# A change to a kernel

A Trainium2 kernel in Tile for eight cores. Each change is traced through the code before it is run; then its result is given, and at the end why.

## The inputs

From the reference program:

~~~python
kernel_name = 'mk_adj_preln_d1_adj_r2_14d646'
~~~

The reference program's inputs, by name, type and shape, before any split over the cores:

~~~text
x: bfloat16 [2048, 256]
adj: bfloat16 [2048, 2048]
L0_gnn_W1: bfloat16 [256, 64]
L0_gnn_W2: bfloat16 [64, 64]
L0_gnn_W3: bfloat16 [256, 64]
L0_gnn_U1: bfloat16 [2, 256, 256]
L0_gnn_U2: bfloat16 [2, 256, 256]
L0_gnn_U3: bfloat16 [2, 256, 256]
L0_gnn_gamma: bfloat16 [256]
L0_gnn_beta: bfloat16 [256]
~~~

## The kernel

This version passes the check below.

~~~python
import concourse.bass as bass
from concourse import mybir
F32 = mybir.dt.float32
BF16 = mybir.dt.bfloat16
I16 = mybir.dt.int16
AF = mybir.ActivationFunctionType
OP = mybir.AluOpType
N, D, DA = 2048, 256, 64
EN = mybir.EngineType
NB = 11
EPS = 1e-5
SHIFT = 41.5
TOP = 0x5D6A
FIRST = TOP - 930
CACT = (896, N)
HW_ = 386
def input_shard_spec():
    return {"x": (("core_a", "core_b", "hbm"), None)}
def kernel(tc, ins, outs):
    nc = tc.nc
    x, adj = ins["x"], ins["adj"]
    W1, W2, W3 = ins["L0_gnn_W1"], ins["L0_gnn_W2"], ins["L0_gnn_W3"]
    U1, U2, U3 = ins["L0_gnn_U1"], ins["L0_gnn_U2"], ins["L0_gnn_U3"]
    gamma, beta = ins["L0_gnn_gamma"], ins["L0_gnn_beta"]
    out = outs[0]
    V, A, T, G, SY = nc.vector, nc.scalar, nc.tensor, nc.gpsimd, nc.sync
    with (
        tc.sbuf_pool(name="sb", bufs=1) as sb,
        tc.sbuf_pool(name="wk", bufs=2) as wk,
        tc.psum_pool(name="psL", bufs=3) as psL,
        tc.psum_pool(name="psf", bufs=2) as psf,
    ):
        x_sb = sb.tile([128, 2, D], BF16, name="x_sb")
        SY.dma_start(out=x_sb[:], in_=x.rearrange("(t p) f -> p t f", p=128))
        A.preload_act_table_set("natural_log_exp_and_others")
        W3s = sb.tile([128, 2, DA], BF16, name="W3s")
        W1s = sb.tile([128, 2, DA], BF16, name="W1s")
        W2s = sb.tile([DA, DA], BF16, name="W2s")
        A.dma_start(out=W3s[:], in_=W3.rearrange("(k p) f -> p k f", p=128))
        A.dma_start(out=W1s[:], in_=W1.rearrange("(k p) f -> p k f", p=128))
        A.dma_start(out=W2s[:], in_=W2[:, :])
        pid = SY.partition_id()
        adjr = sb.tile([128, 2, N], BF16, name="adjr")
        for t in range(2):
            SY.dma_start(out=adjr[:, t, :], in_=adj[bass.ds(pid * 256 + t * 128, 128), :])
        ones = sb.tile([128, 512], BF16, name="ones")
        V.memset(ones[:], 1.0)
        epst = sb.tile([128, 1], F32, name="epst")
        V.memset(epst[:], EPS)
        ident = sb.tile([128, 128], BF16, name="ident")
        G.affine_select(
            out=ident[:], in_=ones[:, 0:128], pattern=[[-1, 128]], compare_op=OP.is_equal,
            fill=0.0, base=0, channel_multiplier=1,
        )
        posI64 = sb.tile([128, 128], BF16, name="posI64")
        V.tensor_scalar(out=posI64[:], in0=ident[:], scalar1=64.0, scalar2=None, op0=OP.mult)
        negI64 = sb.tile([128, 128], BF16, name="negI64")
        V.tensor_scalar(out=negI64[:], in0=ident[:], scalar1=-64.0, scalar2=None, op0=OP.mult)
        delta = sb.tile([128, NB, 2], F32, name="delta")
        for b in range(NB):
            G.memset(delta[:, b, 0:1], -float(1 << (b - 1)) if b else -1.0)
            G.memset(delta[:, b, 1:2], float(1 << (b - 1)) if b else 0.0)
        first_code = sb.tile([128, 1], I16, name="first_code")
        G.memset(first_code[:], FIRST)
        HB = sb.tile([128, 2, HW_], BF16, name="HB")
        HG = sb.tile([128, 8, 2, HW_], BF16, name="HG")
        VB = sb.tile([128, 2, 258], BF16, name="VB")
        VG = sb.tile([128, 8, 2, 258], BF16, name="VG")
        PG = sb.tile([128, 8, 2, 512], BF16, name="PG")
        KG = [[sb.tile([128, 8, 128], BF16, name=f"KG{s}{t}") for t in range(2)] for s in range(2)]
        OG = sb.tile([128, 8, 2, D], BF16, name="OG")
        Pown = sb.tile([128, 2, 512], BF16, name="Pown")
        oown = sb.tile([128, 2, D], BF16, name="oown")
        G.memset(HB[:, :, 384:386], 1.0)
        G.memset(VB[:, :, 256:258], 1.0)
        with tc.collective(
            replica_groups=[list(range(8))],
            shared_outs=[HG[:], VG[:], PG[:], OG[:]] + [KG[s][t][t * 64 : t * 64 + 64] for s in range(2) for t in range(2)],
            sems=9,
        ) as cc:
            sK00, sK01, sH, sP, sK10, sK11, sV, sO0, sO1 = cc.sems
            def send(dst, src, sem, pat):
                inc = cc.remote_dma_broadcast_einops(dst, src, remote_sem=sem, repeat=pat)
                cc.wait_inc(sem, inc, acquire=[dst])
            def rstd_of(mv, name):
                n = mv.shape[1]
                ln = wk.tile([128, n], F32, name=f"ln{name}")
                A.activation(out=ln[:], in_=mv[:, :, 1], func=AF.Ln, bias=epst[:], scale=1.0)
                r = wk.tile([128, n], F32, name=f"rstd{name}")
                A.activation(out=r[:], in_=ln[:], func=AF.Exp, scale=-0.5)
                return r
            order = tc.manual_schedule(engines={EN.PE, EN.DVE, EN.Activation, EN.Pool})
            order.__enter__()
            warm = psL.tile([128, 512], F32, name="L", tag="L")
            for n in range(8):
                T.matmul(out=warm[:], lhsT=ones[:, 0:128], rhs=ones[:], start=True, stop=True)
            st = wk.tile([128, 2, 6], F32, name="stx")
            mv = wk.tile([128, 2, 2], F32, name="mvx")
            xn = sb.tile([128, 2, D], BF16, name="xn")
            hT = sb.tile([128, 2, D], BF16, name="hT")
            Kown = [sb.tile([128, 128], BF16, name=f"Kown{s}") for s in range(2)]
            def send_keys(s, t, sem):
                hs = slice(t * 64, t * 64 + 64)
                send(KG[s][t][hs], Kown[s][hs, :], sem, "R p f -> S p R f")
            rstd, pt = [None] * 2, [None] * 2
            for t in range(2):
                V.bn_stats(out=st[:, t, :], in_=x_sb[:, t, :])
                V.bn_aggr(out=mv[:, t, :], in_=st[:, t, :])
                rstd[t] = rstd_of(mv[:, t : t + 1, :], f"x{t}")
            for t in range(2):
                V.tensor_scalar(out=xn[:, t, :], in0=x_sb[:, t, :], scalar1=mv[:, t, 0:1], scalar2=rstd[t][:],
                                op0=OP.subtract, op1=OP.mult)
                pt[t] = psf.tile([128, 2, 128], BF16, name="f", tag="f")
                for k in range(2):
                    T.transpose(out=pt[t][:, k, :], in_=xn[:, t, k * 128 : k * 128 + 128], identity=ident[:])
            for t in range(2):
                if t == 0:
                    V.tensor_scalar(out=hT[:, :, 0:128], in0=pt[t][:], scalar1=0.0, scalar2=None, op0=OP.max)
                else:
                    A.activation(out=hT[:, :, 128:256], in_=pt[t][:], func=AF.Relu)
            ST = sb.tile([128, 16, 256], BF16, name="ST")
            def transpose_adj(t, g, copy, pool=psf, tag="f"):
                pt = pool.tile([128, 4, 128], BF16, name=tag, tag=tag)
                for a in range(4):
                    T.transpose(out=pt[:, a, :], in_=adjr[:, t, (g * 4 + a) * 128 : (g * 4 + a) * 128 + 128], identity=ident[:])
                copy(out=ST[:, g * 4 : g * 4 + 4, t * 128 : t * 128 + 128], in_=pt[:])
            for t, copy in enumerate((V.tensor_copy, A.copy)):
                kp = psf.tile([128, 128], F32, name="f", tag="f")
                for k in range(2):
                    T.matmul(out=kp[t * 64 : t * 64 + 64, :], lhsT=W3s[:, k, :], rhs=hT[:, k, t * 128 : t * 128 + 128],
                             start=(k == 0), stop=(k == 1))
                copy(out=Kown[0][t * 64 : t * 64 + 64, :], in_=kp[t * 64 : t * 64 + 64, :])
                send_keys(0, t, (sK00, sK01)[t])
            qp = psL.tile([64, 256], F32, name="L", tag="L")
            for k in range(2):
                T.matmul(out=qp[:], lhsT=W1s[:, k, :], rhs=hT[:, k, :], start=(k == 0), stop=(k == 1))
            q1 = sb.tile([64, 256], BF16, name="q1")
            A.copy(out=q1[:], in_=qp[:])
            transpose_adj(0, 0, V.tensor_copy)
            V.tensor_scalar(out=HB[:, :, 0:256], in0=xn[:], scalar1=0.0, scalar2=None, op0=OP.max)
            qp2 = psL.tile([128, 256], F32, name="L", tag="L")
            for c in range(2):
                T.matmul(out=qp2[c * 64 : c * 64 + 64, :], lhsT=W2s[:], rhs=q1[:], start=True, stop=True)
            Q = [sb.tile([128, 256], BF16, name=f"Q{s}") for s in range(2)]
            A.copy(out=Q[0][:], in_=qp2[:])
            transpose_adj(0, 1, A.copy, psL, "L")
            transpose_adj(0, 2, V.tensor_copy)
            pr = psL.tile([128, 2, 2, 64], BF16, name="L", tag="L")
            T.transpose(out=pr[:, 0, :, :].rearrange("p a b -> p (a b)"), in_=Kown[0][:], identity=ident[:])
            for t in range(2):
                T.transpose(out=pr[:, 1, t, :], in_=Q[0][0:64, t * 128 : t * 128 + 128], identity=ident[0:64, 0:64])
            for q in range(2):
                V.tensor_copy(out=HB[:, :, 256 + q * 64 : 320 + q * 64], in_=pr[:, q, :, :])
            send(HG[:], HB[:], sH, "R p t f -> S p R t f")
            transpose_adj(0, 3, V.tensor_copy)
            adjc = sb.tile([128, 16, 256], BF16, name="adjc")
            G.tensor_copy(out=adjc[0:1, 0, 0:1], in_=KG[0][0][0:1, 0, 0:1])
            gate = SY.dma_start(out=adjc[:], in_=adj[:, bass.ds(pid * 256, 256)].rearrange("(j p) f -> p j f", p=128))
            Ucat = sb.tile([128, 2, 1024], BF16, name="Ucat")
            U3s = sb.tile([128, 2, 2, D], BF16, name="U3s")
            gam = sb.tile([128, D], BF16, name="gam")
            bet = sb.tile([128, D], BF16, name="bet")
            with tc.issue_after(gate.ins):
                for s in range(2):
                    for u, U in enumerate((U1, U2)):
                        SY.dma_start(
                            out=Ucat[:, :, s * 512 + u * 256 : s * 512 + u * 256 + 256],
                            in_=U[s].rearrange("(k p) f -> p k f", p=128),
                        )
                    SY.dma_start(out=U3s[:, :, s, :], in_=U3[s].rearrange("(k p) f -> p k f", p=128))
                SY.dma_start(out=gam[:], in_=gamma[None, :].broadcast_to([128, D]))
                SY.dma_start(out=bet[:], in_=beta[None, :].broadcast_to([128, D]))
            class Row:
                def __init__(r, s, it):
                    r.s, r.it, r.nm, r.L, r.bias = s, it, f"{s}{it}", {}, {}
                    r.neg = wk.tile([128, 2], F32, name=f"neg{it}")
                    r.ca = CACT[it]
                def logits(r, c):
                    t = r.L[c] = psL.tile([128, 2, 512], F32, name="L", tag="L")
                    for q in range(2):
                        T.matmul(out=t[:, q, :],
                                 lhsT=Q[r.s][c * 64 : c * 64 + 64, r.it * 128 : r.it * 128 + 128],
                                 rhs=KG[r.s][c][c * 64 : c * 64 + 64, q * 4 : q * 4 + 4, :].rearrange("p a b -> p (a b)"),
                                 start=True, stop=True)
                def rowmax(r, c):
                    neg = r.neg[:, c : c + 1]
                    V.tensor_reduce(out=neg, in_=r.L[c][:].rearrange("p a b -> p (a b)"), axis=mybir.AxisListType.X,
                                    op=OP.max, negate=True)
                    r.bias[c] = wk.tile([128, 1], F32, name=f"bias{c}{r.it}")
                    if c == 0:
                        V.tensor_scalar(out=r.bias[0][:], in0=neg, scalar1=SHIFT, scalar2=None, op0=OP.add)
                    else:
                        V.tensor_scalar(out=r.bias[1][:], in0=neg, scalar1=SHIFT, scalar2=r.bias[0][:], op0=OP.add, op1=OP.min)
                def exp(r, c):
                    if c == 0:
                        r.P = wk.tile([128, N], BF16, name=f"P{r.it}")
                        r.S = wk.tile([128, 3], F32, name=f"S{r.it}")
                        cuts = [0, 1024] if r.ca == N else [0, r.ca, 1024]
                    else:
                        cuts = [1024, N]
                        r.fac = wk.tile([128, 1], F32, name=f"fac{r.it}")
                        A.activation(out=r.fac[:], in_=r.bias[0][:], func=AF.Exp, bias=r.bias[1][:], scale=-1.0)
                    L = r.L[c][:].rearrange("p a b -> p (a b)")
                    for n, (lo, hi) in enumerate(zip(cuts, cuts[1:])):
                        A.activation(out=r.P[:, lo:hi], in_=L[:, lo - c * 1024 : hi - c * 1024], func=AF.Exp, bias=r.bias[c][:],
                                     scale=1.0, accum_out=r.S[:, c * 2 + n : c * 2 + n + 1])
                def rescale(r):
                    V.tensor_scalar(out=r.P[:, 0:1024], in0=r.P[:, 0:1024], scalar1=r.fac[:], scalar2=None, op0=OP.mult)
                    n = 1 if r.ca == N else 2
                    G.tensor_scalar(out=r.S[:, 0:n], in0=r.S[:, 0:n], scalar1=r.fac[:], scalar2=None, op0=OP.mult)
                def start(r):
                    r.code, r.t = first_code[:], first_code[:].bitcast(BF16)
                def constant(r):
                    S = r.S
                    tot = wk.tile([128, 1], F32, name=f"tot{r.it}")
                    r.init = wk.tile([128, 1], F32, name=f"init{r.it}")
                    if r.ca == N:
                        V.tensor_scalar(out=r.init[:], in0=S[:, 0:1], scalar1=S[:, 2:3], scalar2=6.4, op0=OP.add, op1=OP.mult)
                    else:
                        V.tensor_scalar(out=tot[:], in0=S[:, 1:2], scalar1=S[:, 2:3], scalar2=-57.6, op0=OP.add, op1=OP.mult)
                        V.scalar_tensor_tensor(out=r.init[:], in0=S[:, 0:1], scalar=6.4, in1=tot[:], op0=OP.mult, op1=OP.add)
                def bounds(r, b):
                    r.ab = wk.tile([128, 2], F32, name=f"ab{r.it}")
                    G.tensor_tensor(out=r.ab[:], in0=r.code.broadcast_to([128, 2]), in1=delta[:, b, :], op=OP.add)
                def relu(r):
                    r.g = wk.tile([128, 1], F32, name=f"g{r.it}")
                    ju = wk.tile([128, r.ca], BF16, name=f"ju{r.it}")
                    A.activation(out=ju[:], in_=r.P[:, 0 : r.ca], func=AF.Relu, bias=r.t, scale=-1.0, accum_out=r.g[:])
                def u(r):
                    r.f = psf.tile([128, 64], F32, name="f", tag="f")
                    if r.ca < N:
                        u = wk.tile([128, N - r.ca], BF16, name=f"u{r.it}")
                        V.tensor_scalar(out=u[:], in0=r.P[:, r.ca : N], scalar1=r.t, scalar2=None, op0=OP.max)
                        for c in range((N - r.ca) // 64):
                            T.matmul(out=r.f[:], lhsT=posI64[:], rhs=u[:, c * 64 : c * 64 + 64], start=(c == 0), stop=False)
                def v(r, q=0, nq=1):
                    if q == 0:
                        r.vt = wk.tile([128, N], BF16, name=f"v{r.it}")
                    w = N // nq
                    sl = slice(q * w, q * w + w)
                    V.tensor_scalar(out=r.vt[:, sl], in0=r.P[:, sl], scalar1=r.t, scalar2=r.t, op0=OP.is_lt, op1=OP.mult)
                    for c in range(q * w // 64, (q + 1) * w // 64):
                        T.matmul(out=r.f[:], lhsT=negI64[:], rhs=r.vt[:, c * 64 : c * 64 + 64],
                                 start=(r.ca == N and c == 0), stop=(c == 31))
                def red(r):
                    jr = wk.tile([128, 64], BF16, name=f"jr{r.it}")
                    r.d = wk.tile([128, 1], F32, name=f"d{r.it}")
                    V.tensor_scalar(out=jr[:], in0=r.f[:], scalar1=r.g[:], scalar2=r.init[:], op0=OP.add, op1=OP.add, accum_out=r.d[:])
                def clip(r, last=False):
                    nxt = wk.tile([128, 1], I16, name=f"code{r.it}")
                    if r.it == 0 or last:
                        V.scalar_tensor_tensor(out=nxt[:], in0=r.d[:], scalar=r.ab[:, 1:2], in1=r.ab[:, 0:1], op0=OP.min, op1=OP.max)
                    else:
                        G.tensor_scalar(out=nxt[:], in0=r.d[:], scalar1=r.ab[:, 1:2], scalar2=r.ab[:, 0:1], op0=OP.min, op1=OP.max)
                    r.code, r.t = nxt[:], nxt[:].bitcast(BF16)
                def mask(r, q, nq):
                    if q == 0:
                        r.m = wk.tile([128, N], BF16, name="m")
                        r.wT = sb.tile([128, 16, 128], BF16, name=f"wT{r.nm}")
                        r.pt = {}
                    w = N // nq
                    sl = slice(q * w, q * w + w)
                    V.tensor_scalar(out=r.m[:, sl], in0=r.P[:, sl], scalar1=r.t, scalar2=None, op0=OP.is_ge)
                def keep(r, g, ng, e=V):
                    w = N // ng
                    sl = slice(g * w, g * w + w)
                    e.tensor_tensor(out=r.m[:, sl], in0=r.m[:, sl], in1=r.P[:, sl], op=OP.mult)
                def turn(r, g, ng):
                    n = 16 // ng
                    pt = r.pt[g] = psL.tile([128, n, 128], BF16, name="L", tag="L")
                    for a in range(n):
                        T.transpose(out=pt[:, a, :], in_=r.m[:, (g * n + a) * 128 : (g * n + a) * 128 + 128], identity=ident[:])
                def store(r, g, ng, copy):
                    n = 16 // ng
                    copy(out=r.wT[:, g * n : g * n + n, :], in_=r.pt[g][:])
                def apply(r, acc, rhs, g):
                    for jt in range(g * 4, g * 4 + 4):
                        T.matmul(out=acc[:], lhsT=r.wT[:, jt, :], rhs=rhs(jt), start=(jt == 0), stop=(jt == 15))
            fill = []
            late = {V: [], A: [], G: []}
            def flush(e):
                work, late[e] = late[e], []
                for w in work:
                    w()
            def use(budget):
                while fill and budget > 0:
                    cost, work = fill.pop(0)
                    work()
                    budget -= cost
            def drain():
                while fill:
                    use(0.1)
                    flush(A)
                    flush(V)
                    flush(G)
            def search(a, b, per_round, first):
                for k in range(NB):
                    a.bounds(NB - 1 - k)
                    a.relu()
                    if k:
                        flush(A)
                    a.u()
                    if k == 0:
                        b.exp(1)
                    a.v(0, 2)
                    if k == 0:
                        b.rescale()
                    if k >= 1:
                        b.red()
                        b.clip()
                        flush(G)
                    a.v(1, 2)
                    flush(V)
                    if k == 0:
                        a.constant()
                        b.start()
                    b.bounds(NB - 1 - k)
                    b.relu()
                    b.u()
                    b.v()
                    use(first if k < 2 else per_round)
                    if k == 0:
                        b.constant()
                    a.red()
                    a.clip()
                flush(A)
                flush(V)
                flush(G)
                a.mask(0, 1)
                use(0.5)
                a.keep(3, 4, G)
                b.red()
                a.keep(0, 4)
                a.turn(0, 4)
                b.clip(True)
                a.keep(1, 4)
                use(0.2)
                a.turn(1, 4)
                a.keep(2, 4)
                a.turn(2, 4)
                use(0.2)
                a.turn(3, 4)
                for g in range(4):
                    a.store(g, 4, A.copy)
                for q in range(2):
                    b.mask(q, 2)
                    if q == 0:
                        b.keep(1, 4, G)
                        b.keep(0, 4)
                    else:
                        b.keep(2, 4)
                        b.keep(3, 4)
            def close(a, b, apply):
                for g in range(4):
                    apply(a, g)
                    b.turn(g, 4)
                b.store(0, 4, A.copy)
                b.store(1, 4, A.copy)
                b.store(2, 4, A.copy)
            rc = sb.tile([128, 2, 2], F32, name="rc")
            def sums(q, src, t):
                def work():
                    if t == 0:
                        acc["sum"] = psL.tile([128, 2], F32, name="L", tag="L")
                    sc = acc["sum"]
                    for jt in range(16):
                        T.matmul(out=sc[:, t : t + 1], lhsT=src[:, jt, t * 128 : t * 128 + 128],
                                 rhs=ones[:, 0:1], start=(jt == 0), stop=(jt == 15))
                    if t == 1:
                        late[A].append(lambda: A.copy(out=rc[:, q, :], in_=sc[:]))
                        if q == 1:
                            late[A].append(lambda: late[V].append(inverse))
                return work
            def inverse():
                V.tensor_scalar(out=rc[:], in0=rc[:], scalar1=1.0, scalar2=1e-12, op0=OP.add, op1=OP.max)
                V.reciprocal(out=rc[:], in_=rc[:])
            def begin(a, b, hooks):
                a.logits(0)
                hooks[0]()
                a.logits(1)
                hooks[1]()
                b.logits(0)
                hooks[2]()
                a.rowmax(0)
                a.exp(0)
                hooks[3]()
                b.logits(1)
                a.rowmax(1)
                a.exp(1)
                hooks[4]()
                b.rowmax(0)
                b.exp(0)
                hooks[5]()
                a.rescale()
                b.rowmax(1)
                a.start()
            Y = sb.tile([128, 2, D], F32, name="Y")
            base = [HB[:, t, 0:256] for t in range(2)]
            def add_part(t, psum, scale):
                part = wk.tile([128, D], F32, name="part", tag="part", bufs=4)
                if scale is None:
                    A.copy(out=part[:], in_=psum)
                else:
                    A.mul(out=part[:], in_=psum, mul=scale)
                def add():
                    G.tensor_tensor(out=Y[:, t, :], in0=base[t], in1=part[:], op=OP.add)
                    base[t] = Y[:, t, :]
                late[G].append(add)
            GT = sb.tile([128, 2, 256], BF16, name="GT")
            acc = {}
            def gt(k, n, pool, tag):
                def work():
                    if n == 0:
                        acc[k] = pool.tile([128, 256], F32, name=tag, tag=tag)
                    gp = acc[k]
                    if n < 8:
                        for jt in range(n * 2, n * 2 + 2):
                            T.matmul(out=gp[:], lhsT=HG[:, jt // 2, jt % 2, k * 128 : k * 128 + 128], rhs=ST[:, jt, :],
                                     start=(jt == 0), stop=False)
                        return
                    for t in range(2):
                        T.matmul(out=gp[:, t * 128 : t * 128 + 128], lhsT=HB[:, t, k * 128 : k * 128 + 128], rhs=ident[:],
                                 start=False, stop=(t == 1))
                    late[A].append(lambda: A.copy(out=GT[:, k, :], in_=gp[:]))
                return work
            def prod(t, half, pool=psL, tag="L"):
                def work():
                    pp = pool.tile([128, 512], F32, name=tag, tag=tag)
                    for k in range(2):
                        T.matmul(out=pp[:], lhsT=GT[:, k, t * 128 : t * 128 + 128],
                                 rhs=Ucat[:, k, half * 512 : half * 512 + 512], start=(k == 0), stop=(k == 1))
                    if pool is psf:
                        evac(pp)
                    else:
                        late[A].append(lambda: evac(pp))
                def evac(pp):
                    for q in range(2):
                        if half:
                            A.mul(out=Pown[:, t, q * 256 : q * 256 + 256], in_=pp[:, q * 256 : q * 256 + 256], mul=rc[:, q, t : t + 1])
                        else:
                            add_part(t, pp[:, q * 256 : q * 256 + 256], rc[:, q, t : t + 1])
                return work
            rows = [Row(0, 0), Row(0, 1)]
            a, b = rows
            def adj_late(g):
                return lambda: transpose_adj(1, g, A.copy)
            idle = lambda: None
            begin(a, b, (adj_late(0), adj_late(1), idle, adj_late(2), adj_late(3), idle))
            for n in range(5):
                gt(0, n, psL, "L")()
            for k in range(2):
                for n in range(0 if k else 5, 9):
                    fill.append((0.27, gt(k, n, psL, "L")))
            for q, src in enumerate((ST, adjc)):
                for t in range(2):
                    fill.append((0.27 + 10 * q * t, sums(q, src, t)))
            for t in range(2):
                fill.append((0.53, prod(t, 1)))
            KK = sb.tile([128, 2, 2, 64], BF16, name="KK")
            rden = sb.tile([128, 2], F32, name="rden")
            KQ = {}
            def kq(r, *gs):
                if 0 in gs:
                    KQ[r.it] = psf.tile([128, 129], F32, name="f", tag="f")
                for g in gs:
                    r.apply(KQ[r.it], lambda jt: HG[:, jt % 8, jt // 8, 256:385], g)
            def kq_recip(r):
                V.reciprocal(out=rden[:, r.it : r.it + 1], in_=KQ[r.it][:, 128:129])
            def kq_scale(r, *engines):
                it, acc_ = r.it, KQ[r.it]
                for q, e in enumerate(engines):
                    src, dst, by = acc_[:, q * 64 : q * 64 + 64], KK[:, it, q, :], rden[:, it : it + 1]
                    if e is A:
                        A.mul(out=dst, in_=src, mul=by)
                    else:
                        V.tensor_scalar(out=dst, in0=src, scalar1=by, scalar2=None, op0=OP.mult)
            def kq_turn(r):
                it = r.it
                hs = slice(it * 64, it * 64 + 64)
                pk = psf.tile([128, 2, 128], BF16, name="f", tag="f")
                T.transpose(out=pk[hs, 0, :], in_=KK[:, it, 0, :], identity=ident[:])
                V.tensor_copy(out=Kown[1][hs, :], in_=pk[hs, 0, :])
                send_keys(1, it, (sK10, sK11)[it])
                for c in range(2):
                    T.transpose(out=pk[c * 64 : c * 64 + 64, 1, :], in_=KK[:, it, 1, :], identity=ident[:])
                A.copy(out=Q[1][:, it * 128 : it * 128 + 128], in_=pk[:, 1, :])
            XT = sb.tile([128, 2, 2, 128], BF16, name="XT")
            XA = {}
            def xa_part(r, g, pool, tag):
                it = r.it
                if g == 0:
                    XA[it] = pool.tile([128, 2, 128], F32, name=tag, tag=tag)
                k = g // 2
                for jt in range(g % 2 * 8, g % 2 * 8 + 8):
                    T.matmul(out=XA[it][:, k, :], lhsT=HG[:, jt % 8, jt // 8, k * 128 : k * 128 + 128],
                             rhs=r.wT[:, jt, :], start=(jt == 0), stop=(jt == 15))
            def xa_store(r):
                A.copy(out=XT[:, r.it, :, :], in_=XA[r.it][:])
            def prod_v(r, pool, tag):
                it = r.it
                vp = pool.tile([128, 512], F32, name=tag, tag=tag)
                for k in range(2):
                    T.matmul(out=vp[:], lhsT=XT[:, it, k, :], rhs=U3s[:, k, :, :].rearrange("p a b -> p (a b)"),
                             start=(k == 0), stop=(k == 1))
                def evac():
                    A.mul(out=VB[:, it, 0:256], in_=vp[:, 256:512], mul=rden[:, it : it + 1])
                    if it == 1:
                        send(VG[:], VB[:], sV, "R p t f -> S p R t f")
                    add_part(it, vp[:, 0:256], rden[:, it : it + 1])
                if pool is psf:
                    evac()
                else:
                    late[A].append(evac)
            search(a, b, 0.53, 0.8)
            drain()
            close(a, b, kq)
            kq_recip(a)
            kq_scale(a, A, A)
            b.store(3, 4, V.tensor_copy)
            kq(b, 0, 1)
            kq_turn(a)
            kq(b, 2, 3)
            kq_recip(b)
            kq_scale(b, V, A)
            kq_turn(b)
            send(PG[:], Pown[:], sP, "R p t f -> S p R t f")
            xa_part(a, 0, psf, "f")
            prev, rows = rows, [Row(1, 0), Row(1, 1)]
            a, b = rows
            def xa_parts(r, *gs):
                def work():
                    for g in gs:
                        xa_part(r, g, psf, "f")
                return work
            def xa_rest():
                xa_store(prev[0])
                xa_parts(prev[1], 0, 1, 2, 3)()
            def second(t, jt):
                def work():
                    if jt == 0:
                        acc[t] = psL.tile([128, 512], F32, name="L", tag="L")
                    zp = acc[t]
                    T.matmul(out=zp[:], lhsT=ST[:, jt, t * 128 : t * 128 + 128], rhs=PG[:, jt // 2, jt % 2, :],
                             start=(jt == 0), stop=(jt == 15))
                    if jt == 15:
                        late[A].append(lambda: evac(zp))
                def evac(zp):
                    for q in range(2):
                        add_part(t, zp[:, q * 256 : q * 256 + 256], rc[:, q, t : t + 1])
                return work
            def own(t, q):
                def add():
                    part = wk.tile([128, D], F32, name="part", tag="part", bufs=4)
                    G.tensor_scalar(out=part[:], in0=Pown[:, t, q * 256 : q * 256 + 256], scalar1=rc[:, q, t : t + 1],
                                    scalar2=None, op0=OP.mult)
                    G.tensor_tensor(out=Y[:, t, :], in0=base[t], in1=part[:], op=OP.add)
                    base[t] = Y[:, t, :]
                return lambda: late[G].append(add)
            for jt in range(16):
                fill.append((0.27, second(0, jt)))
            for t in range(2):
                fill.append((0.53, prod(t, 0)))
            for t in range(2):
                for q in range(2):
                    fill.append((0.0, own(t, q)))
                    for jt in range(4):
                        fill.append((0.27, second(1, (t * 2 + q) * 4 + jt)))
            for r in prev:
                fill.insert(16 + r.it, (0.53, lambda r=r: prod_v(r, psL, "L")))
            begin(a, b, (xa_parts(prev[0], 1), idle, xa_parts(prev[0], 2), idle, lambda: (xa_parts(prev[0], 3)(), xa_rest()),
                         lambda: xa_store(prev[1])))
            use(2.0)
            xb = sb.tile([128, 2, D], F32, name="xb")
            for t in range(2):
                G.tensor_tensor(out=xb[:, t, :], in0=x_sb[:, t, :], in1=bet[:], op=OP.add)
            def finish(r):
                it = r.it
                av = AV[it]
                rd = wk.tile([128, 1], F32, name="rd")
                V.reciprocal(out=rd[:], in_=av[:, 256:257])
                Y2 = r.Y2 = wk.tile([128, D], F32, name="Y2")
                V.scalar_tensor_tensor(out=Y2[:], in0=av[:, 0:256], scalar=rd[:], in1=Y[:, it, :], op0=OP.mult, op1=OP.add)
                sty = wk.tile([128, 1, 6], F32, name="sty")
                r.mv = wk.tile([128, 1, 2], F32, name="mvy")
                V.bn_stats(out=sty[:, 0, :], in_=Y2[:])
                V.bn_aggr(out=r.mv[:, 0, :], in_=sty[:, 0, :])
                r.rs = rstd_of(r.mv, "y")
            def emit(r):
                it = r.it
                yn = wk.tile([128, D], F32, name="yn")
                V.scalar_tensor_tensor(out=yn[:], in0=r.Y2[:], scalar=r.mv[:, 0, 0:1], in1=gam[:], op0=OP.subtract, op1=OP.mult)
                V.scalar_tensor_tensor(out=oown[:, it, :], in0=yn[:], scalar=r.rs[:], in1=xb[:, it, :], op0=OP.mult, op1=OP.add)
                send(OG[:, :, it, :], oown[:, it, :], (sO0, sO1)[it], "R p f -> S p R f")
            AV = {}
            def av(r, *gs):
                if 0 in gs:
                    AV[r.it] = psf.tile([128, 257], F32, name="f", tag="f")
                for g in gs:
                    r.apply(AV[r.it], lambda jt: VG[:, jt % 8, jt // 8, 0:257], g)
            search(a, b, 0.53, 0.8)
            drain()
            close(a, b, av)
            b.store(3, 4, A.copy)
            av(b, 0, 1, 2, 3)
            finish(a)
            emit(a)
            finish(b)
            emit(b)
            order.__exit__(None, None, None)
        for t in range(2):
            for q, e in enumerate((SY, A)):
                e.dma_start(out=out[q * 1024 : q * 1024 + 1024, :].rearrange("(r t p) f -> p r t f", r=4, t=2)[:, :, t, :],
                            in_=OG[:, q * 4 : q * 4 + 4, t, :])
~~~

## The check

Each version is built for the chip and then run in the instruction-level simulator with its race detector on. The run must end, and the outputs must be finite and agree with the reference within bounds. A version can fail by a data race, a semaphore race, a deadlock, NaN or inf, wrong values, a read of memory that it has not written, or a refusal by the build. The simulator fills memory that was never written with NaN and refuses most reads of bytes that still belong to an earlier tile. Tile gives a tile its slot at its first write; tiles of one tag take their slots in the order in which the code first writes them, while other ready work may be reordered; a deadlock over slots is found when the kernel is built. The race detector takes semaphore waits and drains, with what follows from them, as order. Queue order serves between TensorE's matmuls and transposes, except in the row-tile case below; on another engine it does not order a compute instruction's write after an earlier compute instruction's read, whatever the distance. It also counts as data races, when nothing orders them, two engines on one PSUM bank and 32-partition quadrant, reads included; two matmuls from different row tiles of one tiling mode into one bank and quadrant; and two Pool instructions in which different Q7 cores both read or both write the same 16 partitions, the cores being counted from each operand's start partition. A wait on an engine's compute instruction covers its earlier compute instructions. Most reads of SBUF or PSUM bytes last written under another tensor's name are refused, padding included.

## Change 1, to the kernel above

~~~diff
--- before.py
+++ after.py
@@ -12,8 +12,8 @@
 SHIFT = 41.5
 TOP = 0x5D6A
 FIRST = TOP - 930
-CACT = (896, N)
-HW_ = 386
+CACT = (1024, N)
+HW_ = 130
 def input_shard_spec():
     return {"x": (("core_a", "core_b", "hbm"), None)}
 def kernel(tc, ins, outs):
@@ -62,8 +62,10 @@
             G.memset(delta[:, b, 1:2], float(1 << (b - 1)) if b else 0.0)
         first_code = sb.tile([128, 1], I16, name="first_code")
         G.memset(first_code[:], FIRST)
-        HB = sb.tile([128, 2, HW_], BF16, name="HB")
-        HG = sb.tile([128, 8, 2, HW_], BF16, name="HG")
+        HB = sb.tile([128, 2, D], BF16, name="HB")
+        HG = sb.tile([128, 8, 2, D], BF16, name="HG")
+        RB = sb.tile([128, 2, HW_], BF16, name="RB")
+        RG = sb.tile([128, 8, 2, HW_], BF16, name="RG")
         VB = sb.tile([128, 2, 258], BF16, name="VB")
         VG = sb.tile([128, 8, 2, 258], BF16, name="VG")
         PG = sb.tile([128, 8, 2, 512], BF16, name="PG")
@@ -71,14 +73,14 @@
         OG = sb.tile([128, 8, 2, D], BF16, name="OG")
         Pown = sb.tile([128, 2, 512], BF16, name="Pown")
         oown = sb.tile([128, 2, D], BF16, name="oown")
-        G.memset(HB[:, :, 384:386], 1.0)
+        G.memset(RB[:, :, 128:130], 1.0)
         G.memset(VB[:, :, 256:258], 1.0)
         with tc.collective(
             replica_groups=[list(range(8))],
-            shared_outs=[HG[:], VG[:], PG[:], OG[:]] + [KG[s][t][t * 64 : t * 64 + 64] for s in range(2) for t in range(2)],
-            sems=9,
+            shared_outs=[HG[:], RG[:], VG[:], PG[:], OG[:]] + [KG[s][t][t * 64 : t * 64 + 64] for s in range(2) for t in range(2)],
+            sems=10,
         ) as cc:
-            sK00, sK01, sH, sP, sK10, sK11, sV, sO0, sO1 = cc.sems
+            sK00, sK01, sH, sR, sP, sK10, sK11, sV, sO0, sO1 = cc.sems
             def send(dst, src, sem, pat):
                 inc = cc.remote_dma_broadcast_einops(dst, src, remote_sem=sem, repeat=pat)
                 cc.wait_inc(sem, inc, acquire=[dst])
@@ -124,6 +126,7 @@
                 for a in range(4):
                     T.transpose(out=pt[:, a, :], in_=adjr[:, t, (g * 4 + a) * 128 : (g * 4 + a) * 128 + 128], identity=ident[:])
                 copy(out=ST[:, g * 4 : g * 4 + 4, t * 128 : t * 128 + 128], in_=pt[:])
+            G.tensor_scalar(out=HB[:], in0=xn[:], scalar1=0.0, scalar2=None, op0=OP.max)
             for t, copy in enumerate((V.tensor_copy, A.copy)):
                 kp = psf.tile([128, 128], F32, name="f", tag="f")
                 for k in range(2):
@@ -131,13 +134,13 @@
                              start=(k == 0), stop=(k == 1))
                 copy(out=Kown[0][t * 64 : t * 64 + 64, :], in_=kp[t * 64 : t * 64 + 64, :])
                 send_keys(0, t, (sK00, sK01)[t])
+            send(HG[:], HB[:], sH, "R p t f -> S p R t f")
             qp = psL.tile([64, 256], F32, name="L", tag="L")
             for k in range(2):
                 T.matmul(out=qp[:], lhsT=W1s[:, k, :], rhs=hT[:, k, :], start=(k == 0), stop=(k == 1))
             q1 = sb.tile([64, 256], BF16, name="q1")
             A.copy(out=q1[:], in_=qp[:])
             transpose_adj(0, 0, V.tensor_copy)
-            V.tensor_scalar(out=HB[:, :, 0:256], in0=xn[:], scalar1=0.0, scalar2=None, op0=OP.max)
             qp2 = psL.tile([128, 256], F32, name="L", tag="L")
             for c in range(2):
                 T.matmul(out=qp2[c * 64 : c * 64 + 64, :], lhsT=W2s[:], rhs=q1[:], start=True, stop=True)
@@ -150,8 +153,8 @@
             for t in range(2):
                 T.transpose(out=pr[:, 1, t, :], in_=Q[0][0:64, t * 128 : t * 128 + 128], identity=ident[0:64, 0:64])
             for q in range(2):
-                V.tensor_copy(out=HB[:, :, 256 + q * 64 : 320 + q * 64], in_=pr[:, q, :, :])
-            send(HG[:], HB[:], sH, "R p t f -> S p R t f")
+                V.tensor_copy(out=RB[:, :, q * 64 : 64 + q * 64], in_=pr[:, q, :, :])
+            send(RG[:], RB[:], sR, "R p t f -> S p R t f")
             transpose_adj(0, 3, V.tensor_copy)
             adjc = sb.tile([128, 16, 256], BF16, name="adjc")
             G.tensor_copy(out=adjc[0:1, 0, 0:1], in_=KG[0][0][0:1, 0, 0:1])
@@ -194,30 +197,26 @@
                 def exp(r, c):
                     if c == 0:
                         r.P = wk.tile([128, N], BF16, name=f"P{r.it}")
-                        r.S = wk.tile([128, 3], F32, name=f"S{r.it}")
-                        cuts = [0, 1024] if r.ca == N else [0, r.ca, 1024]
+                        r.S = wk.tile([128, 2], F32, name=f"S{r.it}")
                     else:
-                        cuts = [1024, N]
                         r.fac = wk.tile([128, 1], F32, name=f"fac{r.it}")
                         A.activation(out=r.fac[:], in_=r.bias[0][:], func=AF.Exp, bias=r.bias[1][:], scale=-1.0)
                     L = r.L[c][:].rearrange("p a b -> p (a b)")
-                    for n, (lo, hi) in enumerate(zip(cuts, cuts[1:])):
-                        A.activation(out=r.P[:, lo:hi], in_=L[:, lo - c * 1024 : hi - c * 1024], func=AF.Exp, bias=r.bias[c][:],
-                                     scale=1.0, accum_out=r.S[:, c * 2 + n : c * 2 + n + 1])
+                    A.activation(out=r.P[:, c * 1024 : c * 1024 + 1024], in_=L, func=AF.Exp, bias=r.bias[c][:], scale=1.0,
+                                 accum_out=r.S[:, c : c + 1])
                 def rescale(r):
                     V.tensor_scalar(out=r.P[:, 0:1024], in0=r.P[:, 0:1024], scalar1=r.fac[:], scalar2=None, op0=OP.mult)
-                    n = 1 if r.ca == N else 2
-                    G.tensor_scalar(out=r.S[:, 0:n], in0=r.S[:, 0:n], scalar1=r.fac[:], scalar2=None, op0=OP.mult)
+                    G.tensor_scalar(out=r.S[:, 0:1], in0=r.S[:, 0:1], scalar1=r.fac[:], scalar2=None, op0=OP.mult)
                 def start(r):
                     r.code, r.t = first_code[:], first_code[:].bitcast(BF16)
                 def constant(r):
                     S = r.S
-                    tot = wk.tile([128, 1], F32, name=f"tot{r.it}")
                     r.init = wk.tile([128, 1], F32, name=f"init{r.it}")
                     if r.ca == N:
-                        V.tensor_scalar(out=r.init[:], in0=S[:, 0:1], scalar1=S[:, 2:3], scalar2=6.4, op0=OP.add, op1=OP.mult)
+                        V.tensor_scalar(out=r.init[:], in0=S[:, 0:1], scalar1=S[:, 1:2], scalar2=6.4, op0=OP.add, op1=OP.mult)
                     else:
-                        V.tensor_scalar(out=tot[:], in0=S[:, 1:2], scalar1=S[:, 2:3], scalar2=-57.6, op0=OP.add, op1=OP.mult)
+                        tot = wk.tile([128, 1], F32, name=f"tot{r.it}")
+                        V.tensor_scalar(out=tot[:], in0=S[:, 1:2], scalar1=-57.6, scalar2=None, op0=OP.mult)
                         V.scalar_tensor_tensor(out=r.init[:], in0=S[:, 0:1], scalar=6.4, in1=tot[:], op0=OP.mult, op1=OP.add)
                 def bounds(r, b):
                     r.ab = wk.tile([128, 2], F32, name=f"ab{r.it}")
@@ -288,12 +287,10 @@
                     work()
                     budget -= cost
             def drain():
-                while fill:
-                    use(0.1)
-                    flush(A)
-                    flush(V)
-                    flush(G)
-            def search(a, b, per_round, first):
+                use(1e9)
+                for e in (A, V, G):
+                    flush(e)
+            def search(a, b, budget):
                 for k in range(NB):
                     a.bounds(NB - 1 - k)
                     a.relu()
@@ -302,6 +299,7 @@
                     a.u()
                     if k == 0:
                         b.exp(1)
+                        flush(A)
                     a.v(0, 2)
                     if k == 0:
                         b.rescale()
@@ -318,7 +316,7 @@
                     b.relu()
                     b.u()
                     b.v()
-                    use(first if k < 2 else per_round)
+                    use(budget[k])
                     if k == 0:
                         b.constant()
                     a.red()
@@ -395,13 +393,10 @@
                 b.rowmax(1)
                 a.start()
             Y = sb.tile([128, 2, D], F32, name="Y")
-            base = [HB[:, t, 0:256] for t in range(2)]
+            base = [HB[:, t, :] for t in range(2)]
             def add_part(t, psum, scale):
                 part = wk.tile([128, D], F32, name="part", tag="part", bufs=4)
-                if scale is None:
-                    A.copy(out=part[:], in_=psum)
-                else:
-                    A.mul(out=part[:], in_=psum, mul=scale)
+                V.tensor_scalar(out=part[:], in0=psum, scalar1=scale, scalar2=None, op0=OP.mult)
                 def add():
                     G.tensor_tensor(out=Y[:, t, :], in0=base[t], in1=part[:], op=OP.add)
                     base[t] = Y[:, t, :]
@@ -429,33 +424,57 @@
                     for k in range(2):
                         T.matmul(out=pp[:], lhsT=GT[:, k, t * 128 : t * 128 + 128],
                                  rhs=Ucat[:, k, half * 512 : half * 512 + 512], start=(k == 0), stop=(k == 1))
-                    if pool is psf:
-                        evac(pp)
-                    else:
-                        late[A].append(lambda: evac(pp))
+                    late[V].append(lambda: evac(pp))
                 def evac(pp):
                     for q in range(2):
                         if half:
-                            A.mul(out=Pown[:, t, q * 256 : q * 256 + 256], in_=pp[:, q * 256 : q * 256 + 256], mul=rc[:, q, t : t + 1])
+                            V.tensor_scalar(out=Pown[:, t, q * 256 : q * 256 + 256], in0=pp[:, q * 256 : q * 256 + 256],
+                                            scalar1=rc[:, q, t : t + 1], scalar2=None, op0=OP.mult)
                         else:
                             add_part(t, pp[:, q * 256 : q * 256 + 256], rc[:, q, t : t + 1])
+                    if half and t:
+                        send(PG[:], Pown[:], sP, "R p t f -> S p R t f")
                 return work
             rows = [Row(0, 0), Row(0, 1)]
             a, b = rows
             def adj_late(g):
                 return lambda: transpose_adj(1, g, A.copy)
             idle = lambda: None
-            begin(a, b, (adj_late(0), adj_late(1), idle, adj_late(2), adj_late(3), idle))
-            for n in range(5):
-                gt(0, n, psL, "L")()
-            for k in range(2):
-                for n in range(0 if k else 5, 9):
-                    fill.append((0.27, gt(k, n, psL, "L")))
+            begin(a, b, (lambda: (adj_late(0)(), adj_late(1)()), idle, idle, adj_late(2), adj_late(3), idle))
+            for n in range(9):
+                gt(0, n, psf, "f")()
+            for n in range(3):
+                fill.append((0.27, gt(1, n, psL, "L")))
             for q, src in enumerate((ST, adjc)):
                 for t in range(2):
                     fill.append((0.27 + 10 * q * t, sums(q, src, t)))
+            for n in range(3, 9):
+                fill.append((0.27, gt(1, n, psL, "L")))
             for t in range(2):
                 fill.append((0.53, prod(t, 1)))
+            def second(t, jt):
+                def work():
+                    if jt == 0:
+                        acc[t] = psL.tile([128, 512], F32, name="L", tag="L")
+                    zp = acc[t]
+                    T.matmul(out=zp[:], lhsT=ST[:, jt, t * 128 : t * 128 + 128], rhs=PG[:, jt // 2, jt % 2, :],
+                             start=(jt == 0), stop=(jt == 15))
+                    if jt == 15:
+                        late[V].append(lambda: evac(zp))
+                def evac(zp):
+                    for q in range(2):
+                        add_part(t, zp[:, q * 256 : q * 256 + 256], rc[:, q, t : t + 1])
+                return work
+            def own(t, q):
+                def add():
+                    part = wk.tile([128, D], F32, name="part", tag="part", bufs=4)
+                    G.tensor_scalar(out=part[:], in0=Pown[:, t, q * 256 : q * 256 + 256], scalar1=rc[:, q, t : t + 1],
+                                    scalar2=None, op0=OP.mult)
+                    G.tensor_tensor(out=Y[:, t, :], in0=base[t], in1=part[:], op=OP.add)
+                    base[t] = Y[:, t, :]
+                return lambda: late[G].append(add)
+            for jt in range(16):
+                fill.append((0.27, second(0, jt)))
             KK = sb.tile([128, 2, 2, 64], BF16, name="KK")
             rden = sb.tile([128, 2], F32, name="rden")
             KQ = {}
@@ -463,7 +482,7 @@
                 if 0 in gs:
                     KQ[r.it] = psf.tile([128, 129], F32, name="f", tag="f")
                 for g in gs:
-                    r.apply(KQ[r.it], lambda jt: HG[:, jt % 8, jt // 8, 256:385], g)
+                    r.apply(KQ[r.it], lambda jt: RG[:, jt % 8, jt // 8, 0:129], g)
             def kq_recip(r):
                 V.reciprocal(out=rden[:, r.it : r.it + 1], in_=KQ[r.it][:, 128:129])
             def kq_scale(r, *engines):
@@ -477,13 +496,14 @@
             def kq_turn(r):
                 it = r.it
                 hs = slice(it * 64, it * 64 + 64)
-                pk = psf.tile([128, 2, 128], BF16, name="f", tag="f")
-                T.transpose(out=pk[hs, 0, :], in_=KK[:, it, 0, :], identity=ident[:])
-                V.tensor_copy(out=Kown[1][hs, :], in_=pk[hs, 0, :])
+                pk = psL.tile([128, 128], BF16, name="L", tag="L")
+                T.transpose(out=pk[hs, :], in_=KK[:, it, 0, :], identity=ident[:])
+                V.tensor_copy(out=Kown[1][hs, :], in_=pk[hs, :])
                 send_keys(1, it, (sK10, sK11)[it])
+                pq = psL.tile([128, 128], BF16, name="L", tag="L")
                 for c in range(2):
-                    T.transpose(out=pk[c * 64 : c * 64 + 64, 1, :], in_=KK[:, it, 1, :], identity=ident[:])
-                A.copy(out=Q[1][:, it * 128 : it * 128 + 128], in_=pk[:, 1, :])
+                    T.transpose(out=pq[c * 64 : c * 64 + 64, :], in_=KK[:, it, 1, :], identity=ident[:])
+                A.copy(out=Q[1][:, it * 128 : it * 128 + 128], in_=pq[:])
             XT = sb.tile([128, 2, 2, 128], BF16, name="XT")
             XA = {}
             def xa_part(r, g, pool, tag):
@@ -506,12 +526,9 @@
                     A.mul(out=VB[:, it, 0:256], in_=vp[:, 256:512], mul=rden[:, it : it + 1])
                     if it == 1:
                         send(VG[:], VB[:], sV, "R p t f -> S p R t f")
-                    add_part(it, vp[:, 0:256], rden[:, it : it + 1])
-                if pool is psf:
-                    evac()
-                else:
-                    late[A].append(evac)
-            search(a, b, 0.53, 0.8)
+                    late[V].append(lambda: add_part(it, vp[:, 0:256], rden[:, it : it + 1]))
+                late[A].append(evac)
+            search(a, b, (0.8, 1.07, 0.8, 0.8, 1.0, 0, 0, 0.8, 1.07, 1.07, 1.07))
             drain()
             close(a, b, kq)
             kq_recip(a)
@@ -520,11 +537,11 @@
             kq(b, 0, 1)
             kq_turn(a)
             kq(b, 2, 3)
+            xa_part(a, 0, psf, "f")
             kq_recip(b)
             kq_scale(b, V, A)
             kq_turn(b)
-            send(PG[:], Pown[:], sP, "R p t f -> S p R t f")
-            xa_part(a, 0, psf, "f")
+            xa_part(a, 1, psf, "f")
             prev, rows = rows, [Row(1, 0), Row(1, 1)]
             a, b = rows
             def xa_parts(r, *gs):
@@ -532,32 +549,8 @@
                     for g in gs:
                         xa_part(r, g, psf, "f")
                 return work
-            def xa_rest():
-                xa_store(prev[0])
-                xa_parts(prev[1], 0, 1, 2, 3)()
-            def second(t, jt):
-                def work():
-                    if jt == 0:
-                        acc[t] = psL.tile([128, 512], F32, name="L", tag="L")
-                    zp = acc[t]
-                    T.matmul(out=zp[:], lhsT=ST[:, jt, t * 128 : t * 128 + 128], rhs=PG[:, jt // 2, jt % 2, :],
-                             start=(jt == 0), stop=(jt == 15))
-                    if jt == 15:
-                        late[A].append(lambda: evac(zp))
-                def evac(zp):
-                    for q in range(2):
-                        add_part(t, zp[:, q * 256 : q * 256 + 256], rc[:, q, t : t + 1])
-                return work
-            def own(t, q):
-                def add():
-                    part = wk.tile([128, D], F32, name="part", tag="part", bufs=4)
-                    G.tensor_scalar(out=part[:], in0=Pown[:, t, q * 256 : q * 256 + 256], scalar1=rc[:, q, t : t + 1],
-                                    scalar2=None, op0=OP.mult)
-                    G.tensor_tensor(out=Y[:, t, :], in0=base[t], in1=part[:], op=OP.add)
-                    base[t] = Y[:, t, :]
-                return lambda: late[G].append(add)
-            for jt in range(16):
-                fill.append((0.27, second(0, jt)))
+            for r in prev:
+                fill.append((0.53, lambda r=r: prod_v(r, psL, "L")))
             for t in range(2):
                 fill.append((0.53, prod(t, 0)))
             for t in range(2):
@@ -565,11 +558,8 @@
                     fill.append((0.0, own(t, q)))
                     for jt in range(4):
                         fill.append((0.27, second(1, (t * 2 + q) * 4 + jt)))
-            for r in prev:
-                fill.insert(16 + r.it, (0.53, lambda r=r: prod_v(r, psL, "L")))
-            begin(a, b, (xa_parts(prev[0], 1), idle, xa_parts(prev[0], 2), idle, lambda: (xa_parts(prev[0], 3)(), xa_rest()),
+            begin(a, b, (xa_parts(prev[0], 2), idle, xa_parts(prev[0], 3), lambda: xa_store(prev[0]), xa_parts(prev[1], 0, 1, 2, 3),
                          lambda: xa_store(prev[1])))
-            use(2.0)
             xb = sb.tile([128, 2, D], F32, name="xb")
             for t in range(2):
                 G.tensor_tensor(out=xb[:, t, :], in0=x_sb[:, t, :], in1=bet[:], op=OP.add)
@@ -597,7 +587,7 @@
                     AV[r.it] = psf.tile([128, 257], F32, name="f", tag="f")
                 for g in gs:
                     r.apply(AV[r.it], lambda jt: VG[:, jt % 8, jt // 8, 0:257], g)
-            search(a, b, 0.53, 0.8)
+            search(a, b, (0.6,) * 11)
             drain()
             close(a, b, av)
             b.store(3, 4, A.copy)
~~~

### Trace

1. Hunks in order.
 - CACT[0] 896→1024, HW_ 386→130.
 - HB/HG narrow to D; new RB/RG carry 130 columns.
 - The ones memset moves to RB; `shared_outs` gains RG; `sems` 9→10, with sR.
 - HB's relu moves from V to G and is sent earlier; RB is sent with sR.
 - `exp`: one activation per half; S has 2 columns; `rescale` and `constant` follow.
 - `drain` becomes one pass; `search` takes a budget tuple and flushes A at k=0.
 - `add_part` and `prod` evacuate on V; PG is sent from `prod`'s evac.
 - gt(0) goes to psf; fill is reordered; `second`/`own` move up.
 - `kq` reads RG; `kq_turn` uses two psL tiles; `prod_v` defers.
 - xa parts and hooks are reordered; `use(2.0)` is removed.

2. Split buffers. RB columns 0..63 and 64..127 come from `V.tensor_copy(out=RB[:, :, q * 64 : 64 + q * 64]`, and 128:130 from the memset. `RG[..., 0:129]` therefore ends on a ones column. HG readers use k*128 to k*128+128 with k<2, inside 256. Are HB bytes written before `send(HG...)`? Yes: `G.tensor_scalar(out=HB[:], in0=xn[:]` covers all 512 columns and stands after both xn writes. Operands are SBUF, so GpSimd's lack of PSUM access does not matter. 256+130=386, so the space stays the same; ju grows 256 B per buffer and u shrinks as much.

3. Arithmetic. Old row 0 used 6.4·S[0:896) − 57.6·(rest). New S[:,0] covers 0..1023 and ca=1024, so relu covers those columns, and u covers 1024..2047 with 16 matmuls of 64. `tot` is −57.6·S1, then 6.4·S0+tot. Row 1 uses 6.4·(S0+S1). Rescaling touches S0 alone, the half computed with bias[0]. Every S column is written before `constant`: consistent.

4. First search, fill by hand.
 - k=0 (0.8): gt(1,0..2).
 - k=1 (1.07): three sums at 0.27 leave 0.26, so the 10.27 one also runs.
 - k=2: flush(A) copies rc and queues `inverse`, which V runs in that round's flush(V); then gt(1,3..5).
 - k=3: gt(1,6..8) queues the GT copy.
 - k=4: flush(A) writes GT[:,1]; then prod(0,1) and prod(1,1) (0.53+0.53 against 1.0).
 - k=5: flush(V) runs both evacs and sends PG; budget 0 at k=5 and 6.
 - k=7: second(0,0..2); k=8..10: four each, through jt=14. jt=15 is left to drain.
 The tuple has 11 entries. Is any reader traced before its writer? GT precedes prod, rc's inverse precedes the evac, and the PG send (k=5) precedes its first read (k=7). None is early.

5. psL slots, three of two banks each. k=1 holds gt1, sum0, sum1: exactly three, with b's logits consumed by `b.exp(1)` at k=0. The sums leave in k=2's flush, gt1 at k=4, then two prods until k=5. From k=7 zp is held through the turns. Can `a.turn(2)` get a slot? zp, turn0 and turn1 fill three; turn2 waits for `a.store(0, 4, A.copy)`, an ACT copy needing only turn0, on which no later PE work is waited for. turn3 waits for store1 likewise. Slots come from a free pool, so zp does not have to be next. Then drain emits second(0,15), whose V evac frees zp before b.turn(3) could need it. No cycle.

6. psf slots, two. begin uses adj0, adj1, adj2, adj3, each freed by an ACT copy issued with it. gt(0,·) takes adj2's slot, a.f takes adj3's. b.f is first written in `b.v` and needs gt0's slot. Does the GT copy come early enough? `b.exp(1)` is followed by the new `flush(A)`, before b.v; that line closes it. gt0's matmuls need HG and ST only, and the four adj copies are ahead of it.
 Later: KQ[a], KQ[b], XA[0] (KQ[a] already read by `kq_recip(a)` and `kq_scale(a, A, A)`), XA[1] (KQ[b] read by kq_scale(b)), then a.f after `xa_store(prev[0])`. Each reader is written before the successor's first write.

7. kq_turn. pk and pq are separate psL tiles, so V's and A's reads fall in different banks. The two pq transposes write partitions 0..63 and 64..127 from one row span (all 128 input partitions): they differ in column tile. The Trainium skill's PSUM page allows different column tiles in one bank at once and forbids different row tiles; these are the former. Q[1] is read from the full pq, whose halves are both written.

8. Accumulation bits. sums writes two columns of one bank, with start at each t; the second start clears bits after the first group is complete. XA's two k groups also run one after the other, and gt's last two matmuls use start=False on columns already written. By the PSUM page's `first_mm` rule no open group loses its bits.

9. Second search.
 - k=0 (0.6): prod_v(0), then prod_v(1), as 0.07 remains.
 - k=1: flush(A) writes VB and sends VG; the queued V add_parts run in the same round's flush(V) and free vp. Then prod(0,0), prod(1,0).
 - k=2: flush(G) does two adds; flush(V) writes four parts; then own(0,0) and three seconds.
 - k=7: second(1,15); its evac is at k=8, its G adds at k=9.
 "part" has 4 buffers: at k=2 the two earlier parts are released by G before V needs them. At k=3 G does four adds ahead of own's part, so the slot is free on that queue. No stall.

10. One-pass drain. `use(1e9)`, then A, V, G: second(0,15) queues V evac, V queues G adds, G runs last. Chains go A→V→G only, so nothing is stranded. `acc[0]` and `acc[1]` are shared by gt and second, but gt is finished before k=7 and the late lambdas capture gp or zp locally.

11. V operands: `add_part` and `prod` read one PSUM tensor plus a [128,1] fp32 scalar and write SBUF, legal for VectorE; scale is never None. The PG send reads Pown after both V writes; own only reads it. sR is its own semaphore, incremented by one send only. The internals of `remote_dma_broadcast_einops` are not printed; each send keeps its form.

12. Weighing: no fault was followed to a failure. The riskiest new access is gt(0) in psf beside a.f and b.f; the added `flush(A)` after `b.exp(1)` closes it. Next is zp held across the turns, closed by the ACT stores. The forecast is a pass, with residual doubt about unseen collective internals.

Verdict before the run: it passes the check (chance of passing: 78 in 100).

### Result

The version passed the check.

## Why change 1 passed

A near version read memory that it had not written, or went out of bounds:

~~~text
concourse.bass_interp.WorkerFailure: Worker process crashed during simulation: 1 (exit code 1), 2 (exit code 1), 3 (exit code 1), 4 (exit code 1), 5 (exit code 1), 6 (exit code 1), 7 (exit code 1), 8 (exit code 1)
Worker 1 raised RuntimeError: Attempt to read data for sbuf tensor PG_161 (id: 24) accessed memory that's uninitialized
(The other workers' errors are in this exception's `raised`, and on stderr.)
~~~

From that version to this one (the hunks that bear on the fault; 5 others are left out):

~~~diff
--- before.py
+++ after.py
@@ -430,14 +425,14 @@
                         T.matmul(out=pp[:], lhsT=GT[:, k, t * 128 : t * 128 + 128],
                                  rhs=Ucat[:, k, half * 512 : half * 512 + 512], start=(k == 0), stop=(k == 1))
-                    if pool is psf:
-                        evac(pp)
-                    else:
-                        late[A].append(lambda: evac(pp))
+                    late[V].append(lambda: evac(pp))
                 def evac(pp):
                     for q in range(2):
                         if half:
-                            A.mul(out=Pown[:, t, q * 256 : q * 256 + 256], in_=pp[:, q * 256 : q * 256 + 256], mul=rc[:, q, t : t + 1])
+                            V.tensor_scalar(out=Pown[:, t, q * 256 : q * 256 + 256], in0=pp[:, q * 256 : q * 256 + 256],
+                                            scalar1=rc[:, q, t : t + 1], scalar2=None, op0=OP.mult)
                         else:
                             add_part(t, pp[:, q * 256 : q * 256 + 256], rc[:, q, t : t + 1])
+                    if half and t:
+                        send(PG[:], Pown[:], sP, "R p t f -> S p R t f")
                 return work
             rows = [Row(0, 0), Row(0, 1)]
@@ -449,15 +444,13 @@
             for n in range(9):
                 gt(0, n, psf, "f")()
-            for n in range(9):
+            for n in range(3):
                 fill.append((0.27, gt(1, n, psL, "L")))
             for q, src in enumerate((ST, adjc)):
                 for t in range(2):
                     fill.append((0.27 + 10 * q * t, sums(q, src, t)))
+            for n in range(3, 9):
+                fill.append((0.27, gt(1, n, psL, "L")))
             for t in range(2):
                 fill.append((0.53, prod(t, 1)))
-            fill.append((0.0, lambda: late[A].append(lambda: late[G].append(
-                lambda: send(PG[:], Pown[:], sP, "R p t f -> S p R t f")))))
-            for t in range(2):
-                fill.append((0.53, prod(t, 0)))
             def second(t, jt):
                 def work():
@@ -534,10 +527,7 @@
                     if it == 1:
                         send(VG[:], VB[:], sV, "R p t f -> S p R t f")
-                    add_part(it, vp[:, 0:256], rden[:, it : it + 1])
-                if pool is psf:
-                    evac()
-                else:
-                    late[A].append(evac)
-            search(a, b, (0.8, 0.8, 0.8, 0.8, 0.8, 0.53, 0.53, 1.07, 1.07, 1.07, 1.07))
+                    late[V].append(lambda: add_part(it, vp[:, 0:256], rden[:, it : it + 1]))
+                late[A].append(evac)
+            search(a, b, (0.8, 1.07, 0.8, 0.8, 1.0, 0, 0, 0.8, 1.07, 1.07, 1.07))
             drain()
             close(a, b, kq)
~~~

The change could most easily have broken the order between PG's push and its first read. By the settled rule, `cc.wait_inc` only declares a count; later accesses of `acquire=[dst]` wait for it, and accesses written before it do not. So a matmul reading PG that is written before the `send` waits for nothing.

The near version queued the send as its own fill entry, deferred through `late[A]` and then `late[G]`. With its budgets, k=0..2 take nine `gt(1,n)`, k=3 three sums, k=4 the 10.27 one, k=5 and k=6 one `prod(t, 1)` each. At k=7, 1.07 pays for the send entry (0.0) and two `prod(t, 0)` (1.06). The 0.01 left satisfies `budget > 0`, so `second(0, 0)` is issued too. The deferred send comes only in round k=8. PG was still unwritten, as the message says: "PG_161 ... uninitialized".

In the passing version, `if half and t: send(PG[:], ...)` stands in prod's evac. `prod(1, 1)` is taken at k=4, and `flush(V)` runs its evac at k=5. Budgets of 0 at k=5 and k=6 keep `second(0, 0)` until k=7. It therefore follows the send and waits for sP.

On a chip. No chip run of this version is shown, and a pass in the simulator leaves that open.

The trace in hindsight. Step 4 ends on a false count. After round k=10, the `use(0.5)` behind `a.mask(0, 1)` takes `second(0, 15)`, so that matmul is not left to `drain`, as steps 5 and 10 also assume. Only its V evac waits for `drain`, so zp is still held through the turns and step 5's conclusion stands. Step 6 says that gt0's matmuls need HG and ST only, but `gt(0, 8)` also reads HB and ident, both written earlier. The rest of step 4 decided it: it walks the budgets, puts the PG send at k=5 and the first PG read at k=7, and these recount correctly. The same walk with the near version's tuple and fill order puts `second(0, 0)` at k=7 ahead of its send at k=8. Step 12 ranked the psf slot of gt(0) as the riskiest access, whereas the near run failed at PG's order. The pass settles the slot doubts of steps 5 and 6 and the part buffers of step 9. Step 11 rested on the unprinted `remote_dma_broadcast_einops`.

To carry over. When fill work is re-budgeted and a send is deferred through queued closures, run the budgets round by round, leftovers above zero included, and check that the send and its `wait_inc` are issued before the first read of the destination.
